# A change to a kernel

A Trainium2 kernel in raw Bass. Each change is traced through the code before it is run; then its result is given, and at the end why.

## The inputs

From the reference program:

~~~python
kernel_name = 'mk_conv_seq_d2_conv_nchw128_54ff0b'
~~~

The reference program's inputs, by name, type and shape:

~~~text
x: float32 [8, 128, 64, 64]
L0_conv_qkv_w: float32 [384, 128]
L0_conv_proj_w: float32 [128, 128]
L0_conv_attn_gn_g: float32 [128]
L0_conv_attn_gn_b: float32 [128]
L0_conv_he_dw_w: float32 [384, 1, 3, 3]
L0_conv_he_gn1_g: float32 [384]
L0_conv_he_gn1_b: float32 [384]
L0_conv_he_pw_w: float32 [384, 384]
L0_conv_he_gn2_g: float32 [384]
L0_conv_he_gn2_b: float32 [384]
L0_conv_alpha: float32 [1]
L0_conv_ffn_w1: float32 [256, 128]
L0_conv_ffn_gn1_g: float32 [256]
L0_conv_ffn_gn1_b: float32 [256]
L0_conv_ffn_w2: float32 [128, 256]
L0_conv_ffn_gn2_g: float32 [128]
L0_conv_ffn_gn2_b: float32 [128]
L1_conv_Wq: float32 [16, 128]
L1_conv_bq: float32 [16]
L1_conv_Wk: float32 [16, 128]
L1_conv_bk: float32 [16]
L1_conv_Wv: float32 [128, 128]
L1_conv_bv: float32 [128]
L1_conv_Wo: float32 [128, 128]
L1_conv_bo: float32 [128]
L1_conv_gamma: float32 [1]
~~~

## The kernel

This version passes the check below. Parts that the changes do not touch are left out, as marked.

~~~python
import concourse.bass as bass
from concourse import mybir
from contextlib import ExitStack
import numpy as np
B, C, H, W = 8, 128, 64, 64
N1 = H * W
HH = H // 2
N0 = HH * HH
NH, HD = 8, 16
KEEP = N0 // 2
NT = N0 // 128
PAIRS = NH // 2
R = 16
MT1 = N1 // 128
NCH = N1 // 512
TERMS = [(0, 0), (0, 1), (1, 0), (1, 1), (0, 2), (2, 0)]
KS = 16 * len(TERMS)
KA = KS + 3
COUNTS = 6
NA = 5
BISECT = 32
AIM = KEEP - 4
SLOPE = 6266.0
HALF = 0.02
V_AG, V_AB, V_H1G, V_H1B, V_H2G, V_H2B, V_F1G, V_F1B, V_F2G, V_F2B = 0, 1, 2, 5, 8, 11, 14, 16, 18, 19
V_BQK, V_BV, V_BO, V_ALPHA, V_GAMMA, NVEC = 20, 21, 22, 23, 24, 25
GN_CH = [4, 12, 12, 8, 4]
GN_BLK = [1, 3, 3, 2, 1]
GN_G = [V_AG, V_H1G, V_H2G, V_F1G, V_F2G]
GN_B = [V_AB, V_H1B, V_H2B, V_F1B, V_F2B]
GN_IND = [0, 1, 1, 4, 0]
class Chain:
    def __init__(self, eng, sem):
        self.eng, self.sem, self.n = eng, sem, 0
        eng.sem_clear(sem)
    def did(self, ins):
        self.n += 1
        ins.then_inc(self.sem, 1)
        return ins
    def wait(self):
        self.eng.wait_ge(self.sem, self.n)
    def link(self, ins):
        self.did(ins)
        self.wait()
def dwt_attention_kernel(nc, x, qkvT, projT, dw, pwT, w1T, w2T, qk1T, wv, woT, vec, cst, cstT, out,
                         images=B, taps=None):
    fp32, bf16, u32 = mybir.dt.float32, mybir.dt.bfloat16, mybir.dt.uint32
    ALU, ACT, AX = mybir.AluOpType, mybir.ActivationFunctionType, mybir.AxisListType
    ctx = ExitStack()
    with ctx:
        def sb(name, shape, dt=fp32):
            return ctx.enter_context(nc.sbuf_tensor(name, shape, dt))
        def sem(name):
            return ctx.enter_context(nc.semaphore(name))
        scr0 = nc.dram_tensor("scr0", [3, 2, 128, N0], bf16, kind="Internal").ap()
        scr1 = nc.dram_tensor("scr1", [3, 128, N0], bf16, kind="Internal").ap()
        w_qkv = sb("w_qkv", [128, 384])
        w_proj = sb("w_proj", [128, 128])
        w_dw = sb("w_dw", [128, 27])
        w_pw = sb("w_pw", [128, 3, 384])
        w_1 = sb("w_1", [128, 256])
        w_2 = sb("w_2", [128, 2, 128])
        w_qk1 = sb("w_qk1", [128, 32])
        w_v = sb("w_v", [128, 128])
        w_oT = sb("w_oT", [128, 128])
        w_vo = sb("w_vo", [128, 128])
        vecs = sb("vecs", [128, NVEC])
        gbo = sb("gbo", [128, 1])
        cons = sb("cons", [128, 128 + 8 + 7 + 6 * 32])
        ident = cons[:, 0:128]
        headind = cons[:, 128:136]
        window = cons[:, 136:143]
# ... lines 73 to 76 left out
        diag = sb("diag", [128, 27, 128])
        Xin = sb("Xin", [128, N1])
        X1 = sb("X1", [128, N1])
        arena = sb("arena", [128, 2 * NT, N0])
        QPKP = sb("QPKP", [128, 2, NH, N0], bf16)
        QP, KP = QPKP[:, 0], QPKP[:, 1]
        LL = sb("LL", [128, N0])
        PAD = sb("PAD", [128, 3, HH + 2, HH + 2])
        VT = sb("VT", [128, NT, NH, HD + 1])
        O = sb("O", [128, NT, NH, HD])
        JA = sb("JA", [128, 2, N0])
        JD = sb("JD", [128, 2, N0])
        SUM = sb("SUM", [128, 2, NT])
        CA = sb("CA", [128, 2, NT])
        CD = sb("CD", [128, 2, NT])
        TE = sb("TE", [128, 2, 2, NT])
        BR = sb("BR", [128, 2, 2, 2, NT])
        MK = sb("MK", [128, 2, 2, NT], u32)
        MK2 = sb("MK2", [128, 2, NT], u32)
        E2 = sb("E2", [128, 2, NT])
        DD = sb("DD", [128, 2, 2, NT])
        DR = sb("DR", [128, 2, NT])
        TN = sb("TN", [128, 2, NT])
        M8 = sb("M8", [128, 2, NT, 8])
        OH = sb("OH", [128, 2, NT, 7])
        PM = sb("PM", [128, 2, NT, 7])
        TS = sb("TS", [128, 2, NT])
        TR = sb("TR", [128, 2, NT])
        TP = sb("TP", [128, 2, 3, NT], bf16)
        TPT = sb("TPT", [24, 2, 128], bf16)
        FOUND = sb("FOUND", [128, 2, 1])
        FOUNDI = sb("FOUNDI", [1, 1], mybir.dt.int32)
        RO = sb("RO", [128, NT])
        SSM = sb("SSM", [128, 128])
        RN = sb("RN", [128, 128])
        BN = sb("BN", [128, 16, 6])
        MV = sb("MV", [128, 3, 2])
        ST = sb("ST", [128, 3, 2])
        GG = sb("GG", [32, 2])
        GV = sb("GV", [32, 2])
        SC = sb("SC", [128, 3])
        SH = sb("SH", [128, 3])
        SM = sb("SM", [128, 3])
        MX = sb("MX", [128, 4, NCH])
        MM = sb("MM", [128, 4])
        MR = sb("MR", [128, 4])
        MP = sb("MP", [128, 3, 4], bf16)
        MPT = sb("MPT", [12, 128], bf16)
        RD = sb("RD", [128, 4])
        JAb = JA[:, :, :].rearrange("p a n -> p (a n)").bitcast(bf16).rearrange("p (a n) -> p a n", n=N0)
        JDb = JD[:, :, :].rearrange("p a n -> p (a n)").bitcast(bf16).rearrange("p (a n) -> p a n", n=N0)
        flat = arena[:, :, :].rearrange("p a n -> p (a n)")
        DW = flat[:, 0:4 * N0].rearrange("p (k n) -> p k n", k=4)
        UU = flat[:, 4 * N0:8 * N0].rearrange("p (k n) -> p k n", k=4)
        SQ = flat[:, 8 * N0:10 * N0]
        QK = flat[:, 10 * N0:12 * N0]
        PT = flat[:, 12 * N0:15 * N0].bitcast(bf16).rearrange("p (a n) -> p a n", a=3)
        RE = flat[:, 0:2 * N0].rearrange("p (k c) -> p k c", c=128)
        OC = flat[:, 0:N0]
        Y = flat[:, N0:4 * N0].rearrange("p (k n) -> p k n", k=3)
        DL = flat[:, 4 * N0:8 * N0].rearrange("p (k n) -> p k n", k=4)
        IW = flat[:, 8 * N0:12 * N0].rearrange("p (k n) -> p k n", k=4)
        IX = flat[:, 12 * N0:16 * N0].rearrange("p (k n) -> p k n", k=4)
        HF = flat[:, 0:8 * N0].rearrange("p (o n) -> p o n", o=2)
        F2 = flat[:, 8 * N0:12 * N0]
        Q1 = flat[:, 12 * N0:13 * N0]
        PT1 = flat[:, 13 * N0:15 * N0].bitcast(bf16)[:, 0:3 * N0].rearrange("p (a n) -> p a n", a=3)
        V1 = flat[:, 0:MT1 * 129].rearrange("p (m c) -> p m c", c=129)
        P1 = flat[:, 5 * N0:7 * N0].rearrange("p (k n) -> p k n", n=512)
        ON = flat[:, 7 * N0:7 * N0 + 512].rearrange("p (i c) -> p i c", c=128)
        YO = flat[:, 8 * N0:9 * N0].rearrange("p (k n) -> p k n", n=512)
        QP1 = QPKP[:, 0].rearrange("p h n -> p (h n)")[:, 0:N1]
        KP1 = QPKP[:, 1].rearrange("p h n -> p (h n)")[:, 0:N1]
        PS = ctx.enter_context(nc.psum_tensor("PS", [128, 8, 512], fp32))
        def bank2(k):
            return PS[:, 2 * k:2 * k + 2, :].rearrange("p a n -> p (a n)")
        NWT = 13
        names = """w ws wvo cst xin dwt ll pad qk sq qkc ss ssm re rb qkn p0 r1 p1 p2 scrw qp v vt
          S eva evd t ca cd tp tt tpt qt st e p pv o apair dpair ot oc pj fnd fsum g1 g2 g3 g4 g5 dll cv y pw dl iw x1 xfree
          f1 hc ge f2 f2c f2n x2 q1 q1c p10 r11 p11 p12 scrw1 qp1 v1p v1c m mr mp mt mpt mq st1 e1 pv1 pvd on nt y1 out
          enda endd dset dimg dpr dch dgn pimg poolset""".split()
        s = {n: sem("s_" + n) for n in names}
        block = ctx.enter_context(nc.Block())
        @block.sync
        def _(sp):
            for dst, src in ((w_qkv, qkvT), (w_proj, projT), (w_dw, dw), (w_pw, pwT), (w_1, w1T), (w_2, w2T),
                             (w_qk1, qk1T), (w_v, wv), (w_oT, woT), (vecs, vec), (cons, cst), (indT, cstT)):
                sp.dma_start(dst[:], src).then_inc(s["w"], 16)
            with sp.Fori(0, images) as b:
                sp.wait_ge(s["xfree"], b + 1)
                sp.dma_start(Xin[:, :], x[bass.ds(b, 1)].rearrange("a c n -> c (a n)")).then_inc(s["xin"], 16)
                sp.wait_ge(s["p2"], b + 1)
                for a in range(3):
                    sp.dma_start(scr0[a].rearrange("q p n -> p q n"),
                                 PT[:, a, :].rearrange("p (q n) -> p q n", q=2)).then_inc(s["scrw"], 16)
                sp.wait_ge(s["scrw"], (b + 1) * 48)
                for j, (tq, tk) in enumerate(TERMS):
                    for w, (t, dst) in enumerate(((tq, QP), (tk, KP))):
                        sp.dma_start(dst[16 * j:16 * j + 16], scr0[t, w].rearrange("(h d) n -> d h n", d=HD))\
                            .then_inc(s["qp"], 16)
                with sp.Fori(0, PAIRS) as pr:
                    for hh in range(2):
                        sp.wait_ge(s["tpt"], (b * PAIRS + pr) * 2 + hh + 1)
                        for a in range(3):
                            sp.dma_start(QP[KS + a:KS + a + 1, bass.ds(pr * 2 + hh, 1), :].rearrange("p h (i n) -> p (h i) n", n=128),
                                         TPT[8 * a:8 * a + 8, hh, :]).then_inc(s["qt"], 16)
                sp.wait_ge(s["p12"], b + 1)
                for a in range(3):
                    sp.dma_start(scr1[a], PT1[:, a, :]).then_inc(s["scrw1"], 16)
                sp.wait_ge(s["scrw1"], (b + 1) * 48)
                for j, (tq, tk) in enumerate(TERMS):
                    for w, (t, dst) in enumerate(((tq, QP1), (tk, KP1))):
                        sp.dma_start(dst[16 * j:16 * j + 16].rearrange("p (j n) -> p j n", j=4),
                                     scr1[t].rearrange("(j s) n -> s j n", s=32)[16 * w:16 * w + 16]).then_inc(s["qp1"], 16)
                def max_rows(j, k):
                    sp.wait_ge(s["mpt"], k)
                    for a in range(3):
                        sp.dma_start(QP1[KS + a:KS + a + 1, bass.ds(j * 512, 512)].rearrange("p (i n) -> p i n", n=128),
                                     MPT[4 * a:4 * a + 4, :]).then_inc(s["mq"], 16)
                def store(j, k):
                    sp.wait_ge(s["y1"], k)
                    sp.dma_start(out[bass.ds(b, 1), :, bass.ds(j * 512, 512)].rearrange("a c n -> c (a n)"),
                                 YO[:, 0, :]).then_inc(s["out"], 16)
                max_rows(0, b * NCH + 1)
                with sp.Fori(0, NCH - 1) as j:
                    max_rows(j + 1, b * NCH + j + 2)
                    store(j, b * NCH + j + 1)
                store(NCH - 1, b * NCH + NCH)
            sp.wait_ge(s["out"], (images * NCH + 1) * 16)
        @block.tensor
        def _(pe):
            mm = nc.tensor.matmul
            def gn(b, g, n):
                pe.wait_ge(s["g1"], b * 5 + g + 1)
                for k in range(n):
                    last = mm(PS[0:32, 7, 0:2], inds[:, GN_IND[g] + k, :], ST[:, k, :], start=(k == 0), stop=(k == n - 1))
                last.then_inc(s["g2"], 1)
                pe.wait_ge(s["g4"], b * 5 + g + 1)
                for k in range(n):
                    last = mm(PS[:, 7, 8 + 2 * k:10 + 2 * k], indT[:, GN_IND[g] + k, :], GG[:, :], start=True, stop=True)
                last.then_inc(s["g5"], 1)
            pe.wait_ge(s["w"], 16 * 12)
            mm(PS[:, 0, 0:128], w_v[:, :], w_oT[:, :], start=True, stop=True)
            mm(PS[:, 1, 0:1], w_oT[:, :], vecs[:, V_BV:V_BV + 1], start=True, stop=True).then_inc(s["wvo"], 1)
            pe.wait_ge(s["dset"], DSET)
            with pe.Fori(0, images) as b:
                pe.wait_ge(s["endd"], b + 1)
                pe.wait_ge(s["enda"], b + 1)
                pe.wait_ge(s["ll"], b + 1)
                for g in range(2):
                    for h in range(2):
                        last = mm(PS[:, 2 * g + h, :], w_qkv[:, 128 * g:128 * g + 128], LL[:, 512 * h:512 * h + 512],
                                  start=True, stop=True)
                last.then_inc(s["qk"], 1)
                pe.wait_ge(s["sq"], b + 1)
                for nt in range(NT):
                    for g in range(2):
                        k = nt * 2 + g
                        last = mm(PS[:, 4, 8 * k:8 * k + 8], SQ[:, g * N0 + nt * 128:g * N0 + nt * 128 + 128], headind,
                                  start=True, stop=True)
                last.then_inc(s["ss"], 1)
# ... lines 238 to 248 left out
                with pe.Fori(0, PAIRS) as pr:
                    P = b * PAIRS + pr
                    pe.wait_ge(s["qp"], (b + 1) * 192)
                    pe.wait_ge(s["vt"], b + 1)
                    pe.wait_ge(s["apair"], P + 1)
                    pe.wait_ge(s["dpair"], P + 1)
                    for tl in range(2 * NT):
                        hh, i = divmod(tl, NT)
                        if tl >= 4:
                            pe.wait_ge(s["eva" if tl % 2 == 0 else "evd"], P * NT + (tl - 4) // 2 + 1)
                        for h in range(2):
                            last = mm(PS[:, 2 * (tl % 4) + h, :], QP[0:KS, bass.ds(pr * 2 + hh, 1), 128 * i:128 * i + 128],
                                      KP[0:KS, bass.ds(pr * 2 + hh, 1), 512 * h:512 * h + 512], start=True, stop=True)
                        last.then_inc(s["S"], 1)
                    for hh in range(2):
                        pe.wait_ge(s["fnd"], P * 2 + hh + 1)
                        mm(PS[0:1, 7, 256:257], FOUND[:, hh, :], mhalf[:, 0:1], start=True, stop=True).then_inc(s["fsum"], 1)
                        pe.wait_ge(s["tp"], P * 2 + hh + 1)
                        mm(PS[0:24, 7, 0:128], TP[:, hh].rearrange("p a i -> p (a i)"), identb[:, :],
                           start=True, stop=True).then_inc(s["tt"], 1)
                        pe.wait_ge(s["qt"], (P * 2 + hh + 1) * 48)
                        for mt in range(NT):
                            if hh * NT + mt >= 2:
                                pe.wait_ge(s["p"], P * 2 * NT + hh * NT + mt - 1)
                            for h in range(2):
                                last = mm(PS[:, 2 * (mt % 2) + h, :], KP[0:KA, bass.ds(pr * 2 + hh, 1), 128 * mt:128 * mt + 128],
                                          QP[0:KA, bass.ds(pr * 2 + hh, 1), 512 * h:512 * h + 512], start=True, stop=True)
                            last.then_inc(s["st"], 1)
                        pe.wait_ge(s["p"], P * 2 * NT + hh * NT + NT)
                        if hh == 1:
                            pe.wait_ge(s["o"], P * 2 + 1)
                        for i in range(NT):
                            for mt in range(NT):
                                last = mm(PS[:, 6, 17 * i:17 * i + 17], arena[:, hh * NT + mt, 128 * i:128 * i + 128],
                                          VT[:, mt, bass.ds(pr * 2 + hh, 1), :], start=(mt == 0), stop=(mt == NT - 1))
                        last.then_inc(s["pv"], 1)
                pe.wait_ge(s["o"], (b + 1) * NH)
                for i in range(NT):
                    last = mm(PS[:, i // 4, (i % 4) * 128:(i % 4) * 128 + 128], O[:, i].rearrange("p h d -> p (h d)"), ident,
                              start=True, stop=True)
                last.then_inc(s["ot"], 1)
                pe.wait_ge(s["oc"], b + 1)
                for h in range(2):
                    last = mm(PS[:, 2 + h, :], w_proj[:, :], OC[:, 512 * h:512 * h + 512], start=True, stop=True)
                last.then_inc(s["pj"], 1)
                gn(b, 0, 1)
                pe.wait_ge(s["pad"], (b + 1) * 3)
                pe.wait_ge(s["dll"], b + 1)
                for k in range(3):
                    for h in range(2):
                        for t in range(9):
                            last = mm(PS[:, 2 * k + h, :].rearrange("p (y x) -> p y x", x=HH), diag[:, 9 * k + t, :],
                                      PAD[:, k, 16 * h + t // 3:16 * h + t // 3 + 16, t % 3:t % 3 + HH],
                                      start=(t == 0), stop=(t == 8))
                    last.then_inc(s["cv"], 1)
                gn(b, 1, 3)
                pe.wait_ge(s["y"], (b + 1) * 3)
                for o in range(3):
                    for h in range(2):
                        for k in range(3):
                            last = mm(PS[:, 2 * o + h, :], w_pw[:, k, 128 * o:128 * o + 128], Y[:, k, 512 * h:512 * h + 512],
                                      start=(k == 0), stop=(k == 2))
                    last.then_inc(s["pw"], 1)
                gn(b, 2, 3)
                pe.wait_ge(s["x1"], (b + 1) * 4)
                pe.wait_ge(s["dl"], (b + 1) * 3)
                for k in range(16):
                    o, ch = divmod(k, 8)
                    if k >= 6:
                        pe.wait_ge(s["hc"], b * 16 + k - 5)
                    mm(PS[:, k % 6, :], w_1[:, 128 * o:128 * o + 128], X1[:, 512 * ch:512 * ch + 512],
                       start=True, stop=True).then_inc(s["f1"], 1)
                gn(b, 3, 2)
                for ch in range(8):
# ... lines 323 to 346 left out
                def maxima(j, k, base):
                    i, ch = divmod(k, NCH)
                    if k >= 3 or not isinstance(j, int):
                        pe.wait_ge(s["mr"], base + max(k - 2, 0))
                    mm(PS[:, k % 3, :], QP1[0:KS, bass.ds(j * 512 + 128 * i, 128)], KP1[0:KS, 512 * ch:512 * ch + 512],
                       start=True, stop=True).then_inc(s["m"], 1)
                def maxrow(k):
                    pe.wait_ge(s["mp"], k)
                    mm(PS[0:12, 3, 0:128], MP[:, :, :].rearrange("p a i -> p (a i)"), identb[:, :],
                       start=True, stop=True).then_inc(s["mt"], 1)
                def turn(k):
                    pe.wait_ge(s["on"], k)
                    for i in range(4):
                        last = mm(PS[:, 3, 128 * i:128 * i + 128], ON[:, i, :], ident, start=True, stop=True)
                    last.then_inc(s["nt"], 1)
                def chunk(j, more):
                    J = b * NCH + j
                    pe.wait_ge(s["mq"], (J + 1) * 48)
                    done = 0
                    for mt in range(MT1 + 1):
                        if mt < MT1:
                            if mt >= 2:
                                pe.wait_ge(s["e1"], J * MT1 + mt - 1)
                            mm(PS[:, 4 + mt % 2, :], KP1[0:KA, 128 * mt:128 * mt + 128], QP1[0:KA, bass.ds(j * 512, 512)],
                               start=True, stop=True).then_inc(s["st1"], 1)
                            if more:
                                while done < min(32, (mt + 1) * 4 // 3):
# ... lines 374 to 397 left out
        def _(act):
            A = nc.scalar.activation
            act.wait_ge(s["wvo"], 1)
            A(w_vo[:, :], PS[:, 0, 0:128], ACT.Copy).then_inc(s["ws"], 1)
            act.wait_ge(s["dset"], DSET)
            act.sem_inc(s["enda"], 1)
            act.sem_inc(s["apair"], 1)
            with act.Fori(0, images) as b:
                for k in range(4):
                    act.wait_ge(s["dwt"], b * 4 + k + 1)
                    if k == 0:
                        A(LL[:, :], UU[:, 0, :], ACT.Copy, scale=0.5).then_inc(s["ll"], 1)
                    else:
                        A(PAD[:, k - 1, 1:HH + 1, 1:HH + 1], UU[:, k, :].rearrange("p (y x) -> p y x", x=HH), ACT.Copy,
# ... lines 412 to 414 left out
                A(SQ, qk_ps, ACT.Square).then_inc(s["sq"], 1)
                A(QK, qk_ps, ACT.Copy).then_inc(s["qkc"], 1)
                act.wait_ge(s["v"], b + 1)
                for h in range(2):
                    last = A(VT[:, 4 * h:4 * h + 4, :, 0:HD], PS[:, h, :].rearrange("p (m h d) -> p m h d", h=NH, d=HD), ACT.Copy)
                last.then_inc(s["vt"], 1)
                act.wait_ge(s["qkn"], b + 1)
                A(PT[:, 0, :], QK, ACT.Copy).then_inc(s["p0"], 1)
                act.wait_ge(s["r1"], b + 1)
                A(PT[:, 1, :], QK, ACT.Copy).then_inc(s["p1"], 1)
                with act.Fori(0, PAIRS) as pr:
                    P = b * PAIRS + pr
                    for tl in range(0, 2 * NT, 2):
                        hh, i = divmod(tl, NT)
                        act.wait_ge(s["S"], P * 2 * NT + tl + 1)
                        A(arena[:, tl, :], bank2(tl % 4), ACT.Copy, scale=0.25, accum_out=SUM[:, hh, i:i + 1])\
                            .then_inc(s["eva"], 1)
                    for k in range(COUNTS):
                        for hh in range(2):
                            act.wait_ge(s["t"], P * 2 * COUNTS + 2 * k + hh + 1)
                            for i in range(NA):
                                m = (2 * k + hh) * NA + i
                                if m >= 4:
                                    act.wait_ge(s["ca"], P * 2 * COUNTS * NA + m - 3)
                                A(JAb[:, m % 4, :], arena[:, hh * NT + i, :], ACT.Sign, scale=-1.0, bias=TE[:, hh, 0, i:i + 1],
                                  accum_out=CA[:, hh, i:i + 1]).then_inc(s["ca"], 1)
                    for hh in range(2):
                        act.wait_ge(s["tt"], P * 2 + hh + 1)
                        A(TPT[:, hh, :], PS[0:24, 7, 0:128], ACT.Copy).then_inc(s["tpt"], 1)
                        for mt in range(NT):
                            n = hh * NT + mt
                            act.wait_ge(s["st"], P * 2 * NT + n + 1)
                            if n >= 2:
                                act.wait_ge(s["p"], P * 2 * NT + n - 1)
                            A(JA[:, mt % 2, :], bank2(mt % 2), ACT.Exp, scale=0.25).then_inc(s["e"], 1)
                    act.wait_ge(s["e"], P * 2 * NT + 2 * NT)
                    act.sem_inc(s["apair"], 1)
                act.wait_ge(s["ot"], b + 1)
                A(OC, bank2(0), ACT.Copy).then_inc(s["oc"], 1)
                act.wait_ge(s["cst"], b * 5 + 2)
                for k in range(3):
                    A(Y[:, k, :], bank2(k), ACT.Silu, scale=SC[:, k:k + 1], bias=SH[:, k:k + 1]).then_inc(s["y"], 1)
                act.wait_ge(s["cst"], b * 5 + 3)
                for k in range(3):
                    A(DL[:, 1 + k, :], bank2(k), ACT.Identity, scale=SC[:, k:k + 1], bias=SH[:, k:k + 1]).then_inc(s["dl"], 1)
                for k in range(16):
                    o, ch = divmod(k, 8)
                    act.wait_ge(s["f1"], b * 16 + k + 1)
                    A(HF[:, o, 512 * ch:512 * ch + 512], PS[:, k % 6, :], ACT.Copy).then_inc(s["hc"], 1)
                act.wait_ge(s["cst"], b * 5 + 4)
                for q in range(4):
# ... lines 466 to 468 left out
                for ch in range(8):
                    act.wait_ge(s["f2"], b * 8 + ch + 1)
                    A(F2[:, 512 * ch:512 * ch + 512], PS[:, ch % 6, :], ACT.Copy).then_inc(s["f2c"], 1)
                act.wait_ge(s["cst"], b * 5 + 5)
                for q in range(4):
                    v = F2[:, N0 * q:N0 * q + N0]
                    A(v, v, ACT.Identity, scale=SC[:, 0:1], bias=SH[:, 0:1]).then_inc(s["f2n"], 1)
                act.wait_ge(s["q1"], b + 1)
                A(Q1, bank2(0), ACT.Identity, bias=vecs[:, V_BQK:V_BQK + 1]).then_inc(s["q1c"], 1)
                act.wait_ge(s["q1c"], b + 1)
                A(PT1[:, 0, :], Q1, ACT.Copy).then_inc(s["p10"], 1)
                for k in range(8):
                    act.wait_ge(s["v1p"], b * 8 + k + 1)
                    A(V1[:, 4 * k:4 * k + 4, 0:128], PS[:, 2 + k % 4, :].rearrange("p (m c) -> p m c", c=128), ACT.Copy)\
                        .then_inc(s["v1c"], 1)
                    if k == 3:
                        act.wait_ge(s["r11"], b + 1)
                        A(PT1[:, 1, :], Q1, ACT.Copy).then_inc(s["p11"], 1)
                def maxrow(k):
                    act.wait_ge(s["mt"], k)
                    A(MPT[:, :], PS[0:12, 3, 0:128], ACT.Copy).then_inc(s["mpt"], 1)
                def chunk(j, more):
                    J = b * NCH + j
                    for mt in range(MT1):
                        act.wait_ge(s["st1"], J * MT1 + mt + 1)
                        act.wait_ge(s["pv1"], J * MT1 + mt + 1)
                        A(P1[:, mt % 4, :], PS[:, 4 + mt % 2, :], ACT.Exp, scale=0.25).then_inc(s["e1"], 1)
                        if more and mt == 28:
                            maxrow(J + 2)
# ... lines 498 to 504 left out
        def _(dve):
            V = nc.vector
            def stats_to_channels(ch, g, b, n):
                ch.wait()
                ch.link(V.tensor_tensor(ST[:, 0:n, 1], MV[:, 0:n, 0], MV[:, 0:n, 0], ALU.mult))
                ch.link(V.tensor_tensor(ST[:, 0:n, 1], ST[:, 0:n, 1], MV[:, 0:n, 1], ALU.add))
                V.tensor_copy(ST[:, 0:n, 0], MV[:, 0:n, 0]).then_inc(s["g1"], 1)
                dve.wait_ge(s["g2"], b * 5 + g + 1)
                ch.link(V.tensor_scalar(GG[:, :], PS[0:32, 7, 0:2], 1.0 / GN_CH[g], None, ALU.mult))
                ch.link(V.tensor_tensor(GV[:, 0:1], GG[:, 0:1], GG[:, 0:1], ALU.mult))
                ch.link(V.tensor_tensor(GV[:, 0:1], GG[:, 1:2], GV[:, 0:1], ALU.subtract))
                V.tensor_scalar(GV[:, 0:1], GV[:, 0:1], 0.0, 1e-6, ALU.max, ALU.add).then_inc(s["g3"], 1)
                dve.wait_ge(s["g5"], b * 5 + g + 1)
                bc = PS[:, 7, 8:8 + 2 * n].rearrange("p (k t) -> p k t", t=2)
                ch.link(V.tensor_tensor(SC[:, 0:n], bc[:, :, 1], vecs[:, GN_G[g]:GN_G[g] + n], ALU.mult))
# ... lines 520 to 528 left out
            dve.sem_inc(s["xfree"], 1)
            dve.sem_inc(s["endd"], 1)
            dve.sem_inc(s["dpair"], 1)
# ... lines 532 to 546 left out
            with dve.Fori(0, images) as b:
# ... lines 548 to 551 left out
                dve.wait_ge(s["qkc"], b + 1)
                V.tensor_tensor(QK, QK, PS[:, 4:8, :].rearrange("p a n -> p (a n)"), ALU.mult).then_inc(s["qkn"], 1)
                dve.wait_ge(s["p0"], b + 1)
                V.tensor_tensor(QK, QK, PT[:, 0, :], ALU.subtract).then_inc(s["r1"], 1)
                dve.wait_ge(s["p1"], b + 1)
                V.tensor_tensor(PT[:, 2, :], QK, PT[:, 1, :], ALU.subtract).then_inc(s["p2"], 1)
                with dve.Fori(0, PAIRS) as pr:
                    P = b * PAIRS + pr
                    cp = Chain(dve, s["dpr"])
                    for tl in range(1, 2 * NT, 2):
                        hh, i = divmod(tl, NT)
                        dve.wait_ge(s["S"], P * 2 * NT + tl + 1)
                        V.tensor_scalar(arena[:, tl, :], bank2(tl % 4), 0.25, None, ALU.mult, ALU.add,
                                        accum_out=SUM[:, hh, i:i + 1]).then_inc(s["evd"], 1)
                    dve.wait_ge(s["eva"], P * NT + NT)
                    dve.wait_ge(s["evd"], P * NT + NT)
                    cp.link(V.tensor_scalar(TE[:, :, 0, :], SUM[:, :, :], 1.0 / N0, None, ALU.mult))
                    cp.did(V.tensor_scalar(BR[:, :, 0, 0, :], TE[:, :, 0, :], -HALF, None, ALU.add))
# ... lines 570 to 572 left out
                    def count(hh, k):
                        for i in range(NA, NT):
                            m = (2 * k + hh) * (NT - NA) + i - NA
                            if m >= 4:
                                dve.wait_ge(s["cd"], P * 2 * COUNTS * (NT - NA) + m - 3)
                            V.tensor_scalar(JDb[:, m % 4, :], arena[:, hh * NT + i, :], TE[:, hh, 0, i:i + 1], None,
                                            ALU.is_ge, ALU.add, accum_out=CD[:, hh, i:i + 1]).then_inc(s["cd"], 1)
                    def excess(hh, k):
                        dve.wait_ge(s["ca"], (P * 2 * COUNTS + 2 * k + hh + 1) * NA)
                        dve.wait_ge(s["cd"], (P * 2 * COUNTS + 2 * k + hh + 1) * (NT - NA))
                        cp.did(V.tensor_scalar(TE[:, hh, 1, 0:NA], CA[:, hh, 0:NA], -0.5, float(KEEP - AIM), ALU.mult, ALU.add))
                        cp.link(V.tensor_scalar(TE[:, hh, 1, NA:NT], CD[:, hh, NA:NT], float(-AIM), None, ALU.add))
# ... lines 585 to 610 left out
                    def top8(hh, i):
                        z = JD[:, i % 2, :]
                        cp.link(V.scalar_tensor_tensor(z, arena[:, hh * NT + i, :], TE[:, hh, 0, i:i + 1],
                                                       arena[:, hh * NT + i, :], ALU.is_ge, ALU.subtract, reverse1=True))
                        cp.did(V.max(M8[:, hh, i, :], z))
# ... lines 616 to 643 left out
                    def threshold(hh):
# ... lines 645 to 651 left out
                        cp.did(V.tensor_reduce(TS[:, hh, :], PM[:, hh], AX.X, ALU.add))
                        V.tensor_reduce(FOUND[:, hh, :], OH[:, hh], AX.XY, ALU.add).then_inc(s["fnd"], 1)
                        dve.wait_ge(s["fsum"], P * 2 + hh + 1)
                        cp.link(V.tensor_scalar(FOUNDI[:, :], PS[0:1, 7, 256:257], -2.0, None, ALU.mult))
                        found = dve.value_load(FOUNDI[0:1, 0:1], min_val=0, max_val=N0)
                        with dve.If(found < N0):
                            bisect(hh)
                        cp.link(V.tensor_scalar(TP[:, hh, 0, :], TS[:, hh, :], -2.0, None, ALU.mult))
                        cp.link(V.scalar_tensor_tensor(TR[:, hh, :], TS[:, hh, :], -2.0, TP[:, hh, 0, :], ALU.mult, ALU.subtract))
                        cp.link(V.tensor_copy(TP[:, hh, 1, :], TR[:, hh, :]))
                        V.tensor_tensor(TP[:, hh, 2, :], TR[:, hh, :], TP[:, hh, 1, :], ALU.subtract).then_inc(s["tp"], 1)
                    def mask(hh, mt):
                        n = hh * NT + mt
                        dve.wait_ge(s["e"], P * 2 * NT + n + 1)
                        V.scalar_tensor_tensor(arena[:, n, :], bank2(mt % 2), 0.0, JA[:, mt % 2, :], ALU.is_ge, ALU.mult)\
                            .then_inc(s["p"], 1)
                    def heads_out(hh):
                        dve.wait_ge(s["pv"], P * 2 + hh + 1)
                        sums = PS[:, 6, 0:17 * NT].rearrange("p (i d) -> p i d", d=17)
                        cp.link(V.reciprocal(RO[:, :], sums[:, :, 16]))
                        V.tensor_tensor(O[:, :, bass.ds(pr * 2 + hh, 1), :].rearrange("p i h d -> p i (h d)"), sums[:, :, 0:16],
                                        RO[:, :].unsqueeze(2).to_broadcast([128, NT, 16]), ALU.mult).then_inc(s["o"], 1)
                    excess(0, COUNTS - 1)
                    for i in range(NT):
                        top8(0, i)
                    threshold(0)
                    excess(1, COUNTS - 1)
                    for i in range(NT):
                        top8(1, i)
                        mask(0, i)
                    threshold(1)
                    mask(1, 0)
                    heads_out(0)
                    for mt in range(1, NT):
                        mask(1, mt)
                    heads_out(1)
                    dve.wait_ge(s["o"], P * 2 + 2)
                    dve.sem_inc(s["dpair"], 1)
                    cp.wait()
                dve.wait_ge(s["pj"], b + 1)
                for h in range(2):
                    ch.did(V.bn_stats(BN[:, h, :], PS[:, 2 + h, :]))
                ch.wait()
                ch.did(V.bn_aggr(MV[:, 0, :], BN[:, 0:2, :].rearrange("p a s -> p (a s)")))
                stats_to_channels(ch, 0, b, 1)
                V.tensor_scalar(DL[:, 0, :], bank2(1), SC[:, 0:1], SH[:, 0:1], ALU.mult, ALU.add).then_inc(s["dll"], 1)
                dve.wait_ge(s["dll"], b + 1)
                for g, src in ((1, "cv"), (2, "pw")):
                    for k in range(3):
                        dve.wait_ge(s[src], b * 3 + k + 1)
# ... lines 702 to 709 left out
                for k, (a, c) in enumerate(((0, 0), (1, 0), (0, 1), (1, 1))):
                    dve.wait_ge(s["iw"], b * 4 + k + 1)
                    last = V.scalar_tensor_tensor(xo[:, :, a, :, c], xi[:, :, a, :, c], 1.2,
                                                  IX[:, k, :].rearrange("p (y x) -> p y x", x=HH), ALU.mult, ALU.add)
                    last.then_inc(s["x1"], 1)
                dve.wait_ge(s["x1"], (b + 1) * 4)
                dve.sem_inc(s["xfree"], 1)
                for k in range(16):
# ... lines 718 to 740 left out
                def maxima(k, base):
                    i, c8 = divmod(k, NCH)
                    dve.wait_ge(s["m"], base + k + 1)
                    V.reduce_max(MX[:, i, c8:c8 + 1], PS[:, k % 3, :], AX.X).then_inc(s["mr"], 1)
                def parts(cc, base):
                    dve.wait_ge(s["mr"], base + 32)
                    cc.link(V.tensor_reduce(MM[:, :], MX[:, :, :], AX.X, ALU.max))
                    cc.link(V.tensor_scalar(MP[:, 0, :], MM[:, :], -1.0, None, ALU.mult))
                    cc.link(V.scalar_tensor_tensor(MR[:, :], MM[:, :], -1.0, MP[:, 0, :], ALU.mult, ALU.subtract))
                    cc.link(V.tensor_copy(MP[:, 1, :], MR[:, :]))
                    V.tensor_tensor(MP[:, 2, :], MR[:, :], MP[:, 1, :], ALU.subtract).then_inc(s["mp"], 1)
                def chunk(j, more):
                    J = b * NCH + j
# ... lines 754 to 780 left out
        def _(pool):
            G = nc.gpsimd
            TT = G.tensor_tensor
            pool.wait_ge(s["dset"], DSET)
            def power(b, g):
                pool.wait_ge(s["g3"], b * 5 + g + 1)
                TT(GG[:, 1:2], GV[:, 0:1], mhalf[0:32, 0:1], ALU.pow).then_inc(s["g4"], 1)
            with pool.Fori(0, images) as b:
                pool.sem_clear(s["pimg"])
                pool.wait_ge(s["xin"], (b + 1) * 16)
                pool.wait_ge(s["endd"], b + 1)
                pool.wait_ge(s["enda"], b + 1)
                v = Xin[:, :].rearrange("p (y a x c) -> p y a x c", a=2, x=HH, c=2)
                x1, x2, x3, x4 = v[:, :, 0, :, 0], v[:, :, 1, :, 0], v[:, :, 0, :, 1], v[:, :, 1, :, 1]
                d = [DW[:, k, :].rearrange("p (y x) -> p y x", x=HH) for k in range(4)]
                TT(d[0], x1, x2, ALU.add).then_inc(s["pimg"], 1)
                TT(d[1], x3, x4, ALU.add).then_inc(s["pimg"], 1)
                TT(d[2], x2, x1, ALU.subtract).then_inc(s["pimg"], 1)
                TT(d[3], x4, x3, ALU.subtract).then_inc(s["pimg"], 1)
                pool.wait_ge(s["pimg"], 4)
                for k, (p, q, op) in enumerate(((0, 1, ALU.add), (1, 0, ALU.subtract), (2, 3, ALU.add), (3, 2, ALU.subtract))):
                    TT(UU[:, k, :], DW[:, p, :], DW[:, q, :], op).then_inc(s["dwt"], 1)
                pool.wait_ge(s["dwt"], (b + 1) * 4)
                pool.wait_ge(s["ssm"], b + 1)
                TT(RN[:, :], SSM[:, :], mhalf[:, :], ALU.pow).then_inc(s["pimg"], 1)
                pool.wait_ge(s["pimg"], 5)
                G.tensor_copy(RE.rearrange("p k (h d) -> p (k h) d", d=HD),
                              RN[:, :].unsqueeze(2).to_broadcast([128, 128, HD])).then_inc(s["re"], 1)
                power(b, 0)
                power(b, 1)
                power(b, 2)
                pool.wait_ge(s["dll"], b + 1)
                pool.wait_ge(s["dl"], (b + 1) * 3)
                for k, (p, q, op) in enumerate(((0, 1, ALU.subtract), (0, 1, ALU.add), (2, 3, ALU.subtract), (2, 3, ALU.add))):
                    TT(IW[:, k, :], DL[:, p, :], DL[:, q, :], op).then_inc(s["pimg"], 1)
                pool.wait_ge(s["pimg"], 9)
                for k, (p, q, op) in enumerate(((0, 2, ALU.subtract), (0, 2, ALU.add), (1, 3, ALU.subtract), (1, 3, ALU.add))):
                    TT(IX[:, k, :], IW[:, p, :], IW[:, q, :], op).then_inc(s["iw"], 1)
                power(b, 3)
                power(b, 4)
DSET = 38
_SHAPE = (B, C, H, W)
def laid_out(inputs):
# ... lines 824 to 827 left out
    def cols(v):
        return v.reshape(-1, 128).T
    bqk = np.tile(np.concatenate([L1["bq"], L1["bk"]]), 4).reshape(128, 1)
# ... lines 831 to 839 left out
    head = np.zeros((128, 8), np.float32)
# ... lines 841 to 851 left out
def kernel(**inputs):
    import concourse.bacc as _bacc
    from concourse.bass_utils import run_bass_kernel_spmd as _run
    nc = _bacc.Bacc("TRN2", target_bir_lowering=False, num_devices=1)
    arrays = laid_out(inputs)
    args = [nc.dram_tensor(f"in_{k}", a.shape, mybir.dt.float32, kind="ExternalInput").ap() for k, a in arrays.items()]
    out = nc.dram_tensor("out_0", (B, C, N1), mybir.dt.float32, kind="ExternalOutput").ap()
    dwt_attention_kernel(nc, *args, out)
    r = _run(nc, [{f"in_{k}": a for k, a in arrays.items()}], core_ids=[0])
    return r.results[0]["out_0"].reshape(_SHAPE)
~~~

## The check

Each version is built for the chip and then run in the instruction-level simulator with its race detector on. The run must end, and the outputs must be finite and agree with the reference within bounds. A version can fail by a data race, a semaphore race, a deadlock, NaN or inf, wrong values, a read of memory that it has not written, or a refusal by the build. The simulator fills memory that was never written with NaN and refuses most reads of bytes that still belong to an earlier tile.

## Change 1, to the kernel above

~~~diff
--- before.py
+++ after.py
@@ -54,6 +54,8 @@
             return ctx.enter_context(nc.semaphore(name))
         scr0 = nc.dram_tensor("scr0", [3, 2, 128, N0], bf16, kind="Internal").ap()
         scr1 = nc.dram_tensor("scr1", [3, 128, N0], bf16, kind="Internal").ap()
+        scrO = nc.dram_tensor("scrO", [NH, HD, N0], fp32, kind="Internal").ap()
+        scrD = nc.dram_tensor("scrD", [NH, N0], fp32, kind="Internal").ap()
         w_qkv = sb("w_qkv", [128, 384])
         w_proj = sb("w_proj", [128, 128])
         w_dw = sb("w_dw", [128, 27])
@@ -83,7 +85,9 @@
         LL = sb("LL", [128, N0])
         PAD = sb("PAD", [128, 3, HH + 2, HH + 2])
         VT = sb("VT", [128, NT, NH, HD + 1])
-        O = sb("O", [128, NT, NH, HD])
+        VTP = sb("VTP", [128, NT, 2, HD + 1])
+        OT = sb("OT", [128, 2, 256])
+        OR = sb("OR", [128, 2, 256])
         JA = sb("JA", [128, 2, N0])
         JD = sb("JD", [128, 2, N0])
         SUM = sb("SUM", [128, 2, NT])
@@ -106,7 +110,6 @@
         TPT = sb("TPT", [24, 2, 128], bf16)
         FOUND = sb("FOUND", [128, 2, 1])
         FOUNDI = sb("FOUNDI", [1, 1], mybir.dt.int32)
-        RO = sb("RO", [128, NT])
         SSM = sb("SSM", [128, 128])
         RN = sb("RN", [128, 128])
         BN = sb("BN", [128, 16, 6])
@@ -133,6 +136,7 @@
         PT = flat[:, 12 * N0:15 * N0].bitcast(bf16).rearrange("p (a n) -> p a n", a=3)
         RE = flat[:, 0:2 * N0].rearrange("p (k c) -> p k c", c=128)
         OC = flat[:, 0:N0]
+        OB = flat[:, 12 * N0:13 * N0]
         Y = flat[:, N0:4 * N0].rearrange("p (k n) -> p k n", k=3)
         DL = flat[:, 4 * N0:8 * N0].rearrange("p (k n) -> p k n", k=4)
         IW = flat[:, 8 * N0:12 * N0].rearrange("p (k n) -> p k n", k=4)
@@ -152,13 +156,20 @@
             return PS[:, 2 * k:2 * k + 2, :].rearrange("p a n -> p (a n)")
         NWT = 13
         names = """w ws wvo cst xin dwt ll pad qk sq qkc ss ssm re rb qkn p0 r1 p1 p2 scrw qp v vt
-          S eva evd t ca cd tp tt tpt qt st e p pv o apair dpair ot oc pj fnd fsum g1 g2 g3 g4 g5 dll cv y pw dl iw x1 xfree
+          S eva evd t ca cd tp tt tpt qt st e p pv o od vtp ol apair dpair oc pj fnd fsum g1 g2 g3 g4 g5 dll cv y pw dl iw x1 xfree
           f1 hc ge f2 f2c f2n x2 q1 q1c p10 r11 p11 p12 scrw1 qp1 v1p v1c m mr mp mt mpt mq st1 e1 pv1 pvd on nt y1 out
           enda endd dset dimg dpr dch dgn pimg poolset""".split()
         s = {n: sem("s_" + n) for n in names}
         block = ctx.enter_context(nc.Block())
         @block.sync
         def _(sp):
+            def store_head(b, pr, hh):
+                sp.wait_ge(s["o"], (b * PAIRS + pr) * 2 + hh + 1)
+                for q in range(4):
+                    sp.dma_start(scrO[bass.ds(pr * 2 + hh, 1), :, 256 * q:256 * q + 256].rearrange("h d n -> (h d) n"),
+                                 OT[32 * q:32 * q + HD, hh, :]).then_inc(s["od"], 16)
+                sp.dma_start(scrD[bass.ds(pr * 2 + hh, 1), :].rearrange("h (q n) -> (h q) n", q=4),
+                             OR[HD:128:32, hh, :]).then_inc(s["od"], 16)
             for dst, src in ((w_qkv, qkvT), (w_proj, projT), (w_dw, dw), (w_pw, pwT), (w_1, w1T), (w_2, w2T),
                              (w_qk1, qk1T), (w_v, wv), (w_oT, woT), (vecs, vec), (cons, cst), (indT, cstT)):
                 sp.dma_start(dst[:], src).then_inc(s["w"], 16)
@@ -180,6 +191,12 @@
                         for a in range(3):
                             sp.dma_start(QP[KS + a:KS + a + 1, bass.ds(pr * 2 + hh, 1), :].rearrange("p h (i n) -> p (h i) n", n=128),
                                          TPT[8 * a:8 * a + 8, hh, :]).then_inc(s["qt"], 16)
+                        if hh == 1:
+                            store_head(b, pr, 0)
+                    store_head(b, pr, 1)
+                sp.wait_ge(s["od"], (b + 1) * NH * 80)
+                sp.dma_start(OC, scrO.rearrange("h d n -> (h d) n")).then_inc(s["ol"], 16)
+                sp.dma_start(OB, scrD.unsqueeze(1).to_broadcast([NH, HD, N0])).then_inc(s["ol"], 16)
                 sp.wait_ge(s["p12"], b + 1)
                 for a in range(3):
                     sp.dma_start(scr1[a], PT1[:, a, :]).then_inc(s["scrw1"], 16)
@@ -215,6 +232,12 @@
                 for k in range(n):
                     last = mm(PS[:, 7, 8 + 2 * k:10 + 2 * k], indT[:, GN_IND[g] + k, :], GG[:, :], start=True, stop=True)
                 last.then_inc(s["g5"], 1)
+            def weigh(hh, mt):
+                for q in range(4):
+                    last = mm(PS[32 * q:32 * q + HD + 1, 6 + hh, 0:256], VTP[:, mt, hh, :],
+                              arena[:, hh * NT + mt, 256 * q:256 * q + 256], start=(mt == 0), stop=(mt == NT - 1),
+                              tile_position=(0, 32 * q))
+                return last
             pe.wait_ge(s["w"], 16 * 12)
             mm(PS[:, 0, 0:128], w_v[:, :], w_oT[:, :], start=True, stop=True)
             mm(PS[:, 1, 0:1], w_oT[:, :], vecs[:, V_BV:V_BV + 1], start=True, stop=True).then_inc(s["wvo"], 1)
@@ -267,6 +290,8 @@
                         mm(PS[0:24, 7, 0:128], TP[:, hh].rearrange("p a i -> p (a i)"), identb[:, :],
                            start=True, stop=True).then_inc(s["tt"], 1)
                         pe.wait_ge(s["qt"], (P * 2 + hh + 1) * 48)
+                        if hh == 0:
+                            pe.wait_ge(s["vtp"], P + 1)
                         for mt in range(NT):
                             if hh * NT + mt >= 2:
                                 pe.wait_ge(s["p"], P * 2 * NT + hh * NT + mt - 1)
@@ -274,19 +299,12 @@
                                 last = mm(PS[:, 2 * (mt % 2) + h, :], KP[0:KA, bass.ds(pr * 2 + hh, 1), 128 * mt:128 * mt + 128],
                                           QP[0:KA, bass.ds(pr * 2 + hh, 1), 512 * h:512 * h + 512], start=True, stop=True)
                             last.then_inc(s["st"], 1)
+                            if mt >= 2:
+                                weigh(hh, mt - 2)
+                        pe.wait_ge(s["p"], P * 2 * NT + hh * NT + NT - 1)
+                        weigh(hh, NT - 2)
                         pe.wait_ge(s["p"], P * 2 * NT + hh * NT + NT)
-                        if hh == 1:
-                            pe.wait_ge(s["o"], P * 2 + 1)
-                        for i in range(NT):
-                            for mt in range(NT):
-                                last = mm(PS[:, 6, 17 * i:17 * i + 17], arena[:, hh * NT + mt, 128 * i:128 * i + 128],
-                                          VT[:, mt, bass.ds(pr * 2 + hh, 1), :], start=(mt == 0), stop=(mt == NT - 1))
-                        last.then_inc(s["pv"], 1)
-                pe.wait_ge(s["o"], (b + 1) * NH)
-                for i in range(NT):
-                    last = mm(PS[:, i // 4, (i % 4) * 128:(i % 4) * 128 + 128], O[:, i].rearrange("p h d -> p (h d)"), ident,
-                              start=True, stop=True)
-                last.then_inc(s["ot"], 1)
+                        weigh(hh, NT - 1).then_inc(s["pv"], 1)
                 pe.wait_ge(s["oc"], b + 1)
                 for h in range(2):
                     last = mm(PS[:, 2 + h, :], w_proj[:, :], OC[:, 512 * h:512 * h + 512], start=True, stop=True)
@@ -449,8 +467,6 @@
                             A(JA[:, mt % 2, :], bank2(mt % 2), ACT.Exp, scale=0.25).then_inc(s["e"], 1)
                     act.wait_ge(s["e"], P * 2 * NT + 2 * NT)
                     act.sem_inc(s["apair"], 1)
-                act.wait_ge(s["ot"], b + 1)
-                A(OC, bank2(0), ACT.Copy).then_inc(s["oc"], 1)
                 act.wait_ge(s["cst"], b * 5 + 2)
                 for k in range(3):
                     A(Y[:, k, :], bank2(k), ACT.Silu, scale=SC[:, k:k + 1], bias=SH[:, k:k + 1]).then_inc(s["y"], 1)
@@ -667,10 +683,10 @@
                             .then_inc(s["p"], 1)
                     def heads_out(hh):
                         dve.wait_ge(s["pv"], P * 2 + hh + 1)
-                        sums = PS[:, 6, 0:17 * NT].rearrange("p (i d) -> p i d", d=17)
-                        cp.link(V.reciprocal(RO[:, :], sums[:, :, 16]))
-                        V.tensor_tensor(O[:, :, bass.ds(pr * 2 + hh, 1), :].rearrange("p i h d -> p i (h d)"), sums[:, :, 0:16],
-                                        RO[:, :].unsqueeze(2).to_broadcast([128, NT, 16]), ALU.mult).then_inc(s["o"], 1)
+                        dve.wait_ge(s["od"], (P * 2 + hh) * 80)
+                        head = PS[:, 6 + hh, 0:256]
+                        cp.did(V.tensor_copy(OT[:, hh, :], head))
+                        V.reciprocal(OR[:, hh, :], head).then_inc(s["o"], 1)
                     excess(0, COUNTS - 1)
                     for i in range(NT):
                         top8(0, i)
@@ -688,6 +704,8 @@
                     dve.wait_ge(s["o"], P * 2 + 2)
                     dve.sem_inc(s["dpair"], 1)
                     cp.wait()
+                dve.wait_ge(s["ol"], (b + 1) * 32)
+                V.tensor_tensor(OC, OC, OB, ALU.mult).then_inc(s["oc"], 1)
                 dve.wait_ge(s["pj"], b + 1)
                 for h in range(2):
                     ch.did(V.bn_stats(BN[:, h, :], PS[:, 2 + h, :]))
@@ -806,6 +824,10 @@
                 pool.wait_ge(s["pimg"], 5)
                 G.tensor_copy(RE.rearrange("p k (h d) -> p (k h) d", d=HD),
                               RN[:, :].unsqueeze(2).to_broadcast([128, 128, HD])).then_inc(s["re"], 1)
+                with pool.Fori(0, PAIRS) as pr:
+                    pool.wait_ge(s["vt"], b + 1)
+                    pool.wait_ge(s["pv"], (b * PAIRS + pr) * 2)
+                    G.tensor_copy(VTP[:, :, :, :], VT[:, :, bass.ds(pr * 2, 2), :]).then_inc(s["vtp"], 1)
                 power(b, 0)
                 power(b, 1)
                 power(b, 2)
~~~

### Trace

1. The hunks, in order.
 - DRAM `scrO` [8,16,1024] and `scrD` [8,1024] are added.
 - SBUF `O` becomes `VTP` [128,8,2,17], `OT` [128,2,256] and `OR` [128,2,256]; `RO` goes.
 - `OB` names arena columns 12·N0 to 13·N0.
 - Semaphore `ot` goes; `od`, `vtp`, `ol` come.
 - SP gains `store_head` (five DMAs per head, `od` +80) and the loads of `OC` and `OB` (`ol` +32).
 - PE gains `weigh`: column tiles at 0/32/64/96, bank 6+hh, columns 0:256. It loses the wait on `o` and the transposes of `O`.
 - ACT loses the `OC` copy.
 - DVE `heads_out` becomes a copy and a reciprocal of `PS[:, 6 + hh, 0:256]`; DVE now forms `OC*OB` and increments `oc`.
 - Pool copies `VT` into `VTP` for each pair.

2. Space. `O` and `RO` free 4096+32 B; the new tensors take 1088+2048+2048 = 5184 B, a growth of 1056 B. Added up per partition:
 - printed weights, vectors and `cons`: about 11920; `diag` 13824; `Xin`+`X1` 32768; `arena` 65536; `QPKP` 32768
 - `LL` 4096; `PAD` 13872; `VT` 4352; old `O` 4096; `JA`+`JD` 16384; small tensors about 5300

 That is about 204.9 KB. The left-out lines 73 to 76 hold at least `indT`, `mhalf` and `identb`, near 3840 B by their uses if `inds` lies in `cons`. The new total is then about 209.8 KB against about 208 KiB (about 212,800 B). It fits by about 3 KB, on an estimate of the hidden lines.

3. `weigh` values. With `VTP[:, mt, hh, :]` stationary (K=128, M=17) and `arena[..., 256*q:256*q+256]` moving, row 32q+d is head channel d for query 256q+n, and row 32q+16 is the denominator, given a ones column in `VT`. Outputs start at 0/32/64/96, which the Trainium skill's TensorE page names as the legal column tiles. K is full, so there is one row tile; different column tiles may share a bank. `start=(mt == 0)` clears bits per bank × quadrant, and each q has its own quadrant, so no group clears another.

4. Is each `arena` tile masked before `weigh` reads it? At mt=2 the wait is `p` ≥ 16P+8hh+1, so mask 0 is done and `weigh(hh, 0)` reads tile 0. At mt=7 the wait is +6, and tile 5 is read. Then +7 for tile 6 and +8 for tile 7. This closes on those waits.

5. Bank 7 is shared with `fsum` and the TP transpose. For hh=1, PE writes `PS[0:1, 7, 256:257]`, then `PS[0:24, 7, 0:128]`, then waits `qt`, which follows ACT's copy into `TPT`; DVE read `fsum` before it raised `tp`. `weigh(1, 0)` therefore starts after both readers. The next pair's scores wait on `dpair`, raised after `o` ≥ 2P+2. No bank conflict appears.

6. `VTP`. Pool waits `vt` ≥ b+1 and `pv` ≥ 2P, so the previous pair's `weigh` is over; PE waits `vtp` ≥ P+1 before its first use. The ACT overwrite of `VT` in image b+1 lies behind PE's progress past `vtp`. Pool touches SBUF only. Closed.

7. Is there a cycle? SP issues hh=1's `qt` DMAs before `store_head(b, pr, 0)`. That waits `o` ≥ 2P+1 from `heads_out(0)`, which waits `pv` ≥ 2P+1 and `od` ≥ 160P. `pv` for head 0 needs masks 0 to 7, all issued before `threshold(1)`. `heads_out(1)` waits `od` ≥ (2P+1)·80, exactly all earlier stores; no later store can begin without a later `o`. After the pair loop SP needs 640 per image = 8·80. No cycle, and no wait met by a mixture of increments.

8. The SP wait on `o` must cover the copy into `OT` too, though only the reciprocal increments `o`. The PSUM page calls the VectorE queue strict FIFO; the VectorE page adds that the DRAIN is a start-to-start gap and no data-visibility fence. The reciprocal takes a full pass over 256 columns after the copy, and the SP read follows its completion. The passing `VT` copy on ACT likewise marks only the last of two writes, though that is another engine. A small residual doubt stays here.

9. `OC`, `OB` and DRAM. `OC` is arena tile 0 and `OB` tile 12. Both were last read by `weigh` before `pv`, then `o`, then `od`, which SP waits on in full. `scrO` reuse in the next image goes through `ol`, `oc`, PE, and the next `o`. `IX`, which overlaps `OB`, is written by Pool after `dll`, which DVE raises after `oc`. Layout: `scrO` as (h d) n matches the old transposed order, and rows 16, 48, 80 and 112 of `OR` go to `scrD` by q. The source of `OB` has shape [8,16,1024] against [128,1024]. The passing code gives [1,8,128] against [8,128], so ranks may differ at least by a unit dim; whether the builder accepts this split is not shown.

10. Chain counts. `cp.did` replaces one `cp.link` per head, so `dpr` still gains one each; `cp.wait()` ends the pair before the next clear.

11. What do `copy` and `V.reciprocal(OR[:, hh, :], head)` read in rows that `weigh` does not write? Rows 32q+17 to 32q+31 are untouched, since only M=17 rows are named; the PSUM page says inactive partitions keep their data. So they are stale, not unwritten: in bank 6, for hh=0, they hold scores of tile tl=15 (`2 * (tl % 4) + h` = 6), finite and in general nonzero.

12. Bank 7, hh=1, differs. Rows 0:24, columns 0:128 were last written by the TP transpose. Row 8a+i is part a of tile i, so rows 17 to 23 hold `TP[:, 1, 2, 1:8]`, the third bf16 part of −2·TS. `weigh(1, ...)` rewrites rows 0 to 16 only. Can these be exactly zero? The value is fp32 with 24 bits; two roundings to bf16 leave at most about 7 bits, a signed integer of roughly −64 to 64 units in the last place. Zero occurs about once in 128 or more often. There are 7·128 = 896 such values per odd head, over 32 pairs, so zeros are practically certain in the first pair. The matmul against `identb` carries an exact zero through.

13. `V.reciprocal` then makes 1/0 = inf in `OR[17:24, 1, 0:128]`. Does it reach the output? `OR[HD:128:32, hh, :]` takes rows 16, 48, 80 and 112 only, so it does not, and the finite result would be right. Yet an inf is written on the way by a compute instruction. The old reciprocal ran over denominators alone, so this exposure is new.

14. Weighing. Synchronisation, banks and layout close by the quoted waits. The first thing met is the inf from the reciprocal of stale zeros in bank 7, in the first pair on every schedule; it counts only if the simulator watches intermediate values. Below it rank the DMA shape of `OB` and the single increment for `OT`. The forecast is a stop on a non-finite value on the way, with a pass as the alternative if only outputs are examined.

Verdict before the run: it produces NaN or inf (chance of passing: 42 in 100).

### Result

The version passed the check. It also gave the right result on a Trainium2 chip.

## Why change 1 passed

A near version deadlocked:

~~~text
DeadlockException: Deadlock detected!
simulate(): machine quiescent with 6 timeline(s) still parked — deadlock:
  Core 0: DVE waits for ACT, ACT waits for PE, PE waits for DVE.
  The program has branches, so an instruction said to be still to come may never run.
  Core 0: DVE is stuck at I-3798 (TensorScalarPtr, kernel.py:684): s_e (Sem135) is 8 and must be >= 9. ACT I-2344 (Activation, kernel.py:469) adds 1 on each pass of its loop, and ACT is stuck in that loop at I-2378; 15 more instructions would add to it.
[cut]
~~~

From that version to this one:

~~~diff
--- before.py
+++ after.py
@@ -235,5 +235,5 @@
             def weigh(hh, mt):
                 for q in range(4):
-                    last = mm(PS[32 * q:32 * q + HD + 1, 6, 256 * hh:256 * hh + 256], VTP[:, mt, hh, :],
+                    last = mm(PS[32 * q:32 * q + HD + 1, 6 + hh, 0:256], VTP[:, mt, hh, :],
                               arena[:, hh * NT + mt, 256 * q:256 * q + 256], start=(mt == 0), stop=(mt == NT - 1),
                               tile_position=(0, 32 * q))
@@ -293,6 +293,4 @@
                         if hh == 0:
                             pe.wait_ge(s["vtp"], P + 1)
-                        else:
-                            pe.wait_ge(s["o"], P * 2 + 1)
                         for mt in range(NT):
                             if hh * NT + mt >= 2:
@@ -687,5 +685,5 @@
                         dve.wait_ge(s["pv"], P * 2 + hh + 1)
                         dve.wait_ge(s["od"], (P * 2 + hh) * 80)
-                        head = PS[:, 6, 256 * hh:256 * hh + 256]
+                        head = PS[:, 6 + hh, 0:256]
                         cp.did(V.tensor_copy(OT[:, hh, :], head))
                         V.reciprocal(OR[:, hh, :], head).then_inc(s["o"], 1)
~~~

The riskiest spot is the start of head 1's weighing, which now sits inside the score loop. DVE issues `mask(1, 0)` before `heads_out(0)`, so PE must deliver head 1's first scores before head 0 has been read out.

The near version kept both heads in bank 6 and put `pe.wait_ge(s["o"], P * 2 + 1)` ahead of those scores. Its message shows the cycle. In the first pair `mask(1, 0)` waits `e` ≥ 0 + 8 + 1 = 9 and finds 8. ACT needs `st` from PE, and PE waits for `o`, which only the later `heads_out(0)` raises.

Here `6 + hh` gives each head its own bank, and the wait is gone. `weigh(1, 0)` may write bank 7 while DVE reads bank 6. The PSUM page decides that this is allowed: a collision needs the same bank and quadrant. Head 1's scores use banks 0 to 3.

Bank 7's earlier users are finished: `qt` follows ACT's copy of the transpose, and DVE reads `fsum` before raising `tp`. The next pair's scores wait on `dpair`, raised after `o` ≥ 2P+2.

In the kernel before the change the same `o` wait stood after the whole `st` loop and its `p` waits, so `mask(1, 0)` and `heads_out(0)` could run.

The trace in hindsight. The forecast was wrong at step 14, which built on an inf that step 13 states as a fact. Step 13 rightly found that `OR[HD:128:32, hh, :]` takes rows 16, 48, 80 and 112 only, so an inf in rows 17 to 23 reaches no output. Step 14 let that unread intermediate inf decide the forecast, while conceding that it counts only if the simulator watches intermediate values; the check's own text asks that "the outputs must be finite". The zeros of step 12 are a probability estimate; no run shows whether an inf was formed.

Step 7 found no cycle but never set `mask(1, 0)` before `heads_out(0)` against the removed `if hh == 1` wait. Step 5 cleared bank 7 yet no step asked whether `weigh(1, 0)` meets `heads_out(0)` reading PSUM; `6 + hh` answers it.

The shape doubt of step 9 is settled: the build accepted the `OB` load. The doubt of step 8 showed no fault in the simulator or in the chip run; the ordering of the `OT` copy was not tested separately.

To carry over. When an accumulation moves earlier into a score loop, place every PE wait against the DVE order of masks and read-outs, and check that separate PSUM banks or quadrants, or another wait, replace any removed wait. Follow a suspected inf in unused partitions to the rows that are actually stored before letting it decide the verdict.
